# A change to a kernel

A Trainium2 kernel in raw Bass. Each change is traced through the code before it is run; then its result is given, and at the end why.

## The inputs

From the reference program:

~~~python
kernel_name = 'mk_vit_tower_cls_d1_tok_img512_r4_ab0b83'
~~~

The reference program's inputs, by name, type and shape:

~~~text
x: float32 [64, 3, 224, 224]
cls_tok: float32 [1, 1, 128]
L0_tok_conv_w: float32 [768, 128]
L0_tok_conv_b: float32 [128]
L0_tok_cls_token: float32 [1, 1, 128]
L0_tok_pos_embed: float32 [1, 197, 128]
L0_tok_ln1_w: float32 [4, 128]
L0_tok_ln1_b: float32 [4, 128]
L0_tok_qkv_w: float32 [4, 128, 384]
L0_tok_qkv_b: float32 [4, 384]
L0_tok_proj_w: float32 [4, 128, 128]
L0_tok_proj_b: float32 [4, 128]
L0_tok_ln2_w: float32 [4, 128]
L0_tok_ln2_b: float32 [4, 128]
L0_tok_fc1_w: float32 [4, 128, 256]
L0_tok_fc1_b: float32 [4, 256]
L0_tok_fc2_w: float32 [4, 256, 128]
L0_tok_fc2_b: float32 [4, 128]
L0_tok_norm_w: float32 [128]
L0_tok_norm_b: float32 [128]
L0_attn_Wq: float32 [128, 128]
L0_attn_Wk: float32 [128, 128]
L0_attn_Wv: float32 [128, 128]
L0_attn_Wo: float32 [128, 128]
L0_attn_pW1: float32 [64, 1]
L0_attn_pb1: float32 [64]
L0_attn_pW2: float32 [1, 64]
L0_attn_pb2: float32 [1]
L0_ffn_Wq: float32 [128, 1024]
L0_ffn_bq: float32 [1024]
L0_ffn_keys: float32 [8, 2, 64, 64]
L0_ffn_w_down: float32 [4096, 128]
L0_ffn_w_up: float32 [4096, 128]
~~~

## The kernel

This version passes the check below. Parts that the changes do not touch are left out, as marked.

~~~python
from contextlib import ExitStack
import concourse.bass as bass
from concourse import mybir
ALU = mybir.AluOpType
ACT = mybir.ActivationFunctionType
AX = mybir.AxisListType
F32 = mybir.dt.float32
DIM = 128
HEADS = 8
HD = DIM // HEADS
HID = 256
PATCHES = 196
TOK = PATCHES + 1
C = 99
W = 2 * C
KC = 3 * 16 * 16 // 128
G = 4
# ... lines 18 to 25 left out
class Count:
    made = []
    def __init__(self, sem, per):
        self.sem, self.per = sem, per
        Count.made.append(self)
    def after(self, it, k):
        return it * self.per + (k + 1)
def start(nc):
    with nc.Block() as block:
        @block.gpsimd
        def _(pool):
            for count in Count.made:
                pool.sem_inc(count.sem, 1)
    Count.made.clear()
def build_tower(nc, ctx, B, DEPTH, x_in, base_in, convw_in, layer_in, h, ident):
    NG = B // G
    sb = lambda name, shape: ctx.enter_context(nc.sbuf_tensor(name, shape, F32))
    sem = lambda name: ctx.enter_context(nc.semaphore(name))
    XB = 3
    with ExitStack() as c2:
        xbuf = c2.enter_context(nc.sbuf_tensor("xbuf", [128, XB, KC, W], F32))
        convw = c2.enter_context(nc.sbuf_tensor("convw", [128, KC, DIM], F32))
        base = c2.enter_context(nc.sbuf_tensor("base", [C, 2, 2, DIM], F32))
        emb = [c2.enter_context(nc.psum_tensor(f"emb{i}", [C, 2, DIM], F32)) for i in range(2)]
        x_loaded = [sem(f"x_loaded{i}") for i in range(XB)]
        consts_loaded, x_pad, emb_done, emb_taken, base_done = (
            sem(n) for n in ("consts_loaded", "x_pad", "emb_done", "emb_taken", "base_done"))
        block = c2.enter_context(nc.Block())
        @block.sync
        def _(sp):
            sp.wait_ge(x_pad, 1)
            sp.dma_start(convw[:], convw_in).then_inc(consts_loaded, 16)
            sp.dma_start(base[:], base_in).then_inc(consts_loaded, 16)
            for i in range(B):
                if i >= XB:
                    sp.wait_ge(emb_done, i - XB + 1)
                sp.dma_start(xbuf[:, i % XB, :, 0:PATCHES], x_in[i]).then_inc(x_loaded[i % XB], 16)
        @block.tensor
        def _(pe):
            pe.wait_ge(consts_loaded, 32)
            for i in range(B):
                pe.wait_ge(x_loaded[i % XB], 16 * (i // XB + 1))
                if i >= 2:
                    pe.wait_ge(emb_taken, i - 1)
                for c in range(2):
                    for k in range(KC):
                        mm = nc.tensor.matmul(emb[i % 2][:, c, :], xbuf[:, i % XB, k, c * C:c * C + C],
                                              convw[:, k, :], start=(k == 0), stop=(k == KC - 1))
                mm.then_inc(emb_done, 1)
        @block.vector
        def _(dve):
            nc.vector.memset(xbuf[:, :, :, PATCHES:W], 0.0).then_inc(x_pad, 1)
            dve.wait_ge(consts_loaded, 32)
            nc.vector.tensor_tensor(base[:, 0], base[:, 0], base[:, 1], ALU.add).then_inc(base_done, 1)
            dve.wait_ge(base_done, 1)
            for i in range(B):
                dve.wait_ge(emb_done, i + 1)
                nc.vector.tensor_tensor(h[:, i], emb[i % 2][:], base[:, 0], ALU.add).then_inc(emb_taken, 1)
    BF16 = mybir.dt.bfloat16
    NPAIR = 2
    with ExitStack() as c2:
        sb = lambda name, shape, dt=F32: c2.enter_context(nc.sbuf_tensor(name, shape, dt))
        wts = sb("wts", [128, NW])
        identb = sb("identb", [128, 128], BF16)
        stats = sb("stats", [C, 2, G, 2, 6])
        mv = sb("mv", [C, 2, G, 2, 2])
        rstd = sb("rstd", [C, 2, G, 2])
        neghalf = sb("neghalf", [C, G, 2])
        z = sb("z", [C, 2, G, 2, DIM])
        yT = sb("yT", [128, 2, G, W])
        parts = sb("parts", [128, 2, PARTS, G, W], BF16)
        rest = sb("rest", [128, 2, 2, W])
        qs = sb("qs", [STACK + PARTS, 2, HEADS, G, W], BF16)
        ks = sb("ks", [STACK + PARTS, 2, HEADS, G, W], BF16)
        vaug = sb("vaug", [C, 2, G, 2, HEADS, 32])
        negmax = sb("negmax", [C, G, 2, HEADS])
        mrest = sb("mrest", [C, 2, 2, HEADS])
        mparts = sb("mparts", [C, G, 2, PARTS, HEADS], BF16)
        mrows = sb("mrows", [PARTS * HEADS, G, W], BF16)
        probs = sb("probs", [C, 4, 2, 2, W])
        oraw = sb("oraw", [128, 2, 2, W])
        rsum = sb("rsum", [C, 2, 2, 4])
        o = sb("o", [C, G, 2, DIM])
        oT = sb("oT", [128, G, W])
        gT = sb("gT", [128, G // 2, 2, 2, W])
        PAIR = [c2.enter_context(nc.psum_tensor(f"PAIR{i}", [C, 2, 512], F32)) for i in range(NPAIR)]
# ... lines 112 to 142 stand in the diff
        assert len(uses) % 2 == 0
        place = {u: (n % 2, n // 2) for n, u in enumerate(uses)}
        fuses = [("ln1", a) for a in range(G // 2)] + [(name, a) for a in range(G // 2) for name in ("q", "k", "v")]
        fuses += [("max", j) for j in range(G)]
        fplace = {u: (n % 2, n // 2) for n, u in enumerate(fuses)}
        work_ready = [Count(sem(f"work_ready{b}"), len(uses) // 2) for b in range(2)]
        work_taken = [Count(sem(f"work_taken{b}"), len(uses) // 2) for b in range(2)]
        front_ready = [Count(sem(f"front_ready{b}"), len(fuses) // 2) for b in range(2)]
        front_taken = [Count(sem(f"front_taken{b}"), len(fuses) // 2) for b in range(2)]
        wts_loaded = sem("wts_loaded")
        filled = sem("filled")
        spare = sem("spare")
        stats_done = [Count(sem(f"stats_done{n}"), 2 * G) for n in range(2)]
        mv_done = [Count(sem(f"mv_done{n}"), 1) for n in range(2)]
        veps_done = [Count(sem(f"veps_done{n}"), 1) for n in range(2)]
        rstd_done = [Count(sem(f"rstd_done{n}"), 1) for n in range(2)]
        z_done = [Count(sem(f"z_done{n}"), G) for n in range(2)]
        bias_added = [Count(sem(f"bias_added{n}"), 1) for n in range(2)]
        high_done = Count(sem("high_done"), G)
        rest_done = Count(sem("rest_done"), G)
        mid_done = Count(sem("mid_done"), G)
        low_done = Count(sem("low_done"), G)
        stacked = [Count(sem(f"stacked{a}"), 16 * 2 * len(QPARTS)) for a in range(G // 2)]
        pair_ready = [Count(sem(f"pair_ready{b}"), 4 * G) for b in range(NPAIR)]
        pair_taken = [Count(sem(f"pair_taken{b}"), 4 * G) for b in range(NPAIR)]
        msplit = Count(sem("msplit"), G * 5)
        max_stacked = [Count(sem(f"max_stacked{j}"), 16) for j in range(G)]
        av_half = Count(sem("av_half"), G)
        rsum_done = Count(sem("rsum_done"), G)
        start(nc)
        block = c2.enter_context(nc.Block())
        def steps(eng, front, rest_of_front=None):
            with eng.Fori(0, DEPTH) as layer:
                eng.wait_ge(wts_loaded, layer * 16 + 16)
                eng.sem_inc(spare, 1)
                front(layer * (NG + 1), 0, 0)
                with eng.Fori(0, NG // 2) as pair:
                    for par in range(2):
                        g = pair * 2 + par
                        yield layer * NG + g, layer * (NG + 1) + g, g * G, (g + 1) % NG * G, par
                if rest_of_front:
                    rest_of_front(layer * (NG + 1) + NG, 0)
        def upto(eng, count, it, k):
            eng.wait_ge(count.sem, count.after(it, k))
        def ready(eng, it, *use):
            b, n = place[use]
            upto(eng, work_ready[b], it, n + 1)
            return WK[b]
        def taken(eng, it, *use):
            b, n = place[use]
            upto(eng, work_taken[b], it, n + 1)
        def free(eng, it, *use):
            b, n = place[use]
            upto(eng, work_taken[b], it, n)
            return WK[b]
        def fready(eng, f, *use):
            b, n = fplace[use]
            upto(eng, front_ready[b], f, n + 1)
            return FR[b]
        def ftaken(eng, f, *use):
            b, n = fplace[use]
            upto(eng, front_taken[b], f, n + 1)
        def ffree(eng, f, *use):
            b, n = fplace[use]
            upto(eng, front_taken[b], f, n)
            return FR[b]
        def is_fready(*use):
            return front_ready[fplace[use][0]].sem
        def is_ftaken(*use):
            return front_taken[fplace[use][0]].sem
        def is_ready(*use):
            return work_ready[place[use][0]].sem
        def is_taken(*use):
            return work_taken[place[use][0]].sem
        def seat_ready(eng, it, what, j, p):
            upto(eng, pair_ready[SEAT[what]], it, 4 * j + p + 1)
            return PAIR[SEAT[what]]
        def seat_taken(eng, it, what, j, p):
            upto(eng, pair_taken[SEAT[what]], it, 4 * j + p + 1)
        def seat_free(eng, it, what, j, p):
# ... lines 223 to 226 left out
        def _(sp):
# ... lines 228 to 240 left out
            with sp.Fori(0, DEPTH) as layer:
# ... lines 242 to 245 left out
                for j in range(EARLY):
                    stack_max(layer * (NG + 1), 0, j)
                with sp.Fori(0, NG // 2) as pair:
                    for par in range(2):
                        it = layer * NG + pair * 2 + par
                        f = layer * (NG + 1) + pair * 2 + par
                        for j in range(EARLY, G):
                            stack_max(f, par, j)
                        stack(it, f + 1, 1 - par)
                        for j in range(EARLY):
                            stack_max(f + 1, 1 - par, j)
                for j in range(EARLY, G):
# ... lines 258 to 263 left out
        def _(pe):
# ... lines 265 to 278 left out
            def front(f, piece):
                if piece == 0:
                    for a in range(G // 2):
                        turn_norm(ffree(pe, f, "ln1", a), f, 0, a, is_fready("ln1", a))
                    return
                a = piece - 1
                assert fplace["q", a][0] == fplace["ln1", a][0]
                for name, col in (("q", QW), ("k", KW)):
                    nc.tensor.matmul(ffree(pe, f, name, a)[:, 0:2 * W], wts[:, col:col + 128], yT[:, 0, 2 * a:2 * a + 2, :],
                                     start=True, stop=True).then_inc(is_fready(name, a), 1)
                rows(ffree(pe, f, "v", a), a, yT[:, 0], VW, is_fready("v", a))
            def scores(f, par, j, p):
                if p == 0 and j % 2 == 0:
                    upto(pe, stacked[j // 2], f, stacked[j // 2].per)
                ps = seat_free(pe, f, "S", j, p)
# ... lines 294 to 297 left out
                mm.then_inc(pair_ready[SEAT["S"]].sem, 1)
# ... lines 299 to 337 left out
            def layer_front(f, img, par):
                for piece in range(3):
                    front(f, piece)
                maxima(f, par, range(EARLY))
            def maxima(f, par, images):
                for j in images:
                    for p in range(4):
                        scores(f, par, j, p)
                    turn_max(f, j)
            for it, f, img, next_img, par in steps(pe, layer_front, lambda f, par: maxima(f, par, range(EARLY, G))):
                for step in plan:
                    what, a = step[0], step[1]
                    if what == "front":
                        front(f + 1, a)
                    elif what == "S":
                        scores(f, par, a, step[2])
                    elif what == "next S":
# ... lines 355 to 360 left out
                        turn(it, a)
                    elif what == "max":
                        turn_max(f, a)
                    elif what == "next max":
                        turn_max(f + 1, a)
                    elif what == "oT":
                        ps = free(pe, it, "oT", a)
                        for j in (2 * a, 2 * a + 1):
                            taken(pe, it, "turn", j)
                            for c in range(2):
                                mm = nc.tensor.transpose(ps[:, (j % 2) * W + c * C:(j % 2) * W + c * C + C], o[:, j, c, :], ident[0:C, 0:C])
                        mm.then_inc(is_ready("oT", a), 1)
                    elif what == "proj":
                        taken(pe, it, "oT", a)
                        rows(free(pe, it, "proj", a), a, oT, PW, is_ready("proj", a))
                    elif what == "ln2":
                        turn_norm(free(pe, it, "ln2", a), it, 1, a, is_ready("ln2", a))
                    elif what == "f1":
                        hh = step[2]
                        ps = free(pe, it, "f1", a, hh)
                        taken(pe, it, "ln2", a)
                        nc.tensor.matmul(ps[:, 0:2 * W], wts[:, F1W + 128 * hh:F1W + 128 * hh + 128],
                                         yT[:, 1, 2 * a:2 * a + 2, :], start=True, stop=True).then_inc(is_ready("f1", a, hh), 1)
                    elif what == "f2":
                        ps = free(pe, it, "f2", a)
                        taken(pe, it, "f1", a, 0)
                        taken(pe, it, "f1", a, 1)
                        for jj in range(2):
                            for c in range(2):
                                n = jj * 2 + c
                                for hh in range(2):
                                    mm = nc.tensor.matmul(ps[0:C, n * 128:n * 128 + 128], gT[:, a, hh, jj, c * C:c * C + C],
                                                          wts[:, F2W + 128 * hh:F2W + 128 * hh + 128],
                                                          start=(hh == 0), stop=(hh == 1))
                        mm.then_inc(is_ready("f2", a), 1)
        @block.scalar
        def _(act):
            A = nc.scalar
            def front(f, piece):
                if piece == 0:
                    for a in range(G // 2):
                        ps = fready(act, f, "ln1", a)
                        A.activation(flat(yT[:, 0, 2 * a:2 * a + 2, :]), ps[:, 0:2 * W], ACT.Identity,
                                     scale=wts[:, LN1W:LN1W + 1], bias=wts[:, LN1B:LN1B + 1]).then_inc(is_ftaken("ln1", a), 1)
                    return
                a = piece - 1
                for s in stacked:
                    upto(act, s, f, 0)
                for t, (name, b) in enumerate((("q", QB), ("k", KB))):
                    ps = fready(act, f, name, a)
                    A.activation(flat(parts[:, t, 0, 2 * a:2 * a + 2, :]), ps[:, 0:2 * W], ACT.Identity,
                                 bias=wts[:, b:b + 1]).then_inc(high_done.sem, 1)
            def copy_max(f, j):
                ps = fready(act, f, "max", j)
                upto(act, max_stacked[j], f, 0)
                A.copy(mrows[:, j].rearrange("p (q w) -> p q w", q=2),
                       ps[:].bitcast(BF16)[0:PARTS * HEADS, 0:200].rearrange("p (q w) -> p q w", q=2)[:, :, 0:C]
                       ).then_inc(is_ftaken("max", j), 1)
            def layer_front(f, img, par):
                for piece in range(3):
                    front(f, piece)
                for j in range(EARLY):
                    copy_max(f, j)
            def rest_of_front(f, par):
                for j in range(EARLY, G):
                    copy_max(f, j)
            for it, f, img, next_img, par in steps(act, layer_front, rest_of_front):
                for i in range(G + 1):
                    for p in range(4):
                        if i < G:
                            ps = seat_ready(act, it, "ST", i, p)
                            if i >= 1 and p == 0:
                                upto(act, av_half, it, i)
                            if i >= 1 and p == 2:
                                ready(act, it, "av", i - 1, 0)
                            A.activation(probs[:, p].rearrange("p h k w -> p h (k w)"), ps[:, :, 0:2 * W], ACT.Exp,
                                         scale=float(HD) ** -0.5).then_inc(pair_taken[SEAT["ST"]].sem, 1)
                        if p == 0 and i >= 1:
                            ps = ready(act, it, "av", i - 1, 0)
                            if i >= 3:
# ... lines 441 to 450 stand in the diff
                for a in range(G // 2):
                    ps = ready(act, it, "ln2", a)
                    A.activation(flat(yT[:, 1, 2 * a:2 * a + 2, :]), ps[:, 0:2 * W], ACT.Identity,
                                 scale=wts[:, LN2W:LN2W + 1], bias=wts[:, LN2B:LN2B + 1]).then_inc(is_taken("ln2", a), 1)
                    for hh in range(2):
                        ps = ready(act, it, "f1", a, hh)
                        A.activation(flat(gT[:, a, hh]), ps[:, 0:2 * W], ACT.Gelu,
                                     bias=wts[:, F1B + hh:F1B + hh + 1]).then_inc(is_taken("f1", a, hh), 1)
                for j in range(EARLY):
                    copy_max(f + 1, j)
        @block.vector
        def _(dve):
            V = nc.vector
            V.memset(ks[STACK:STACK + PARTS], 1.0).then_inc(filled, 1)
            V.memset(vaug[:, :, :, :, :, 0:HD + 1], 1.0).then_inc(filled, 1)
            V.memset(vaug[:, :, :, :, :, HD + 1:32], 0.0).then_inc(filled, 1)
            V.tensor_copy(identb[:], ident[:]).then_inc(filled, 1)
            def statistics(it, img, n):
                for j in range(G):
                    for c in range(2):
                        V.bn_stats(stats[:, n, j, c, :], h[:, img + j, c, :]).then_inc(stats_done[n].sem, 1)
                upto(dve, stats_done[n], it, 2 * G)
                dve.sem_inc(spare, 1)
                for j in range(G):
                    for c in range(2):
                        agg = V.bn_aggr(mv[:, n, j, c, :], stats[:, n, j, c, :])
                agg.then_inc(mv_done[n].sem, 1)
            def normalise(it, img, n):
                upto(dve, rstd_done[n], it, 1)
                for j in range(G):
                    for c in range(2):
                        zz = V.tensor_scalar(z[:, n, j, c, :], h[:, img + j, c, :], mv[:, n, j, c, 0:1],
                                             rstd[:, n, j, c:c + 1], ALU.subtract, ALU.mult)
                    zz.then_inc(z_done[n].sem, 1)
            def front(f, par, a):
                pair = slice(2 * a, 2 * a + 2)
                for t, (name, b) in enumerate((("q", QB), ("k", KB))):
                    n = 2 * a + t
                    upto(dve, high_done, f, n + 1)
                    ps = FR[fplace[(name, a)][0]]
                    part = lambda i: flat(parts[:, t, i, pair, :])
                    rs = flat(rest[:, t])
                    V.scalar_tensor_tensor(rs, ps[:, 0:2 * W], wts[:, b:b + 1], part(0), ALU.add, ALU.subtract
                                           ).then_inc(is_ftaken(name, a), 1)
                    ftaken(dve, f, name, a)
                    V.tensor_copy(part(1), rs).then_inc(mid_done.sem, 1)
                    upto(dve, mid_done, f, n + 1)
                    V.tensor_tensor(part(2), rs, part(1), ALU.subtract).then_inc(low_done.sem, 1)
                    upto(dve, low_done, f, n + 1)
                ps = fready(dve, f, "v", a)
                for jj in range(2):
                    vv = V.tensor_tensor(
                        vaug[:, par, 2 * a + jj, :, :, 0:HD],
                        ps[0:C, jj * 256:jj * 256 + 256].rearrange("p (n h e) -> p n h e", n=2, h=HEADS),
                        wts[0:C, VB:VB + 128].rearrange("p (n h e) -> p n h e", n=1, h=HEADS).to_broadcast([C, 2, HEADS, HD]),
                        ALU.add)
                vv.then_inc(is_ftaken("v", a), 1)
            def layer_front(f, img, par):
                statistics(f, img, 0)
                normalise(f, img, 0)
                for a in range(G // 2):
# ... lines 512 to 519 stand in the diff
                                    axis=AX.X, op=ALU.max, negate=True).then_inc(pair_taken[SEAT["S"]].sem, 1)
            def rest_of_front(f, par):
                for j in range(EARLY, G):
                    maxima(f, j)
            def add_to_h(it, img, name, n, a):
                if a == 0:
                    upto(dve, bias_added[n], it, 1)
                ps = ready(dve, it, name, a)
                hp = h[:, bass.ds(img + 2 * a, 2), :, :].rearrange("p i c d -> p (i c d)")
# ... lines 529 to 537 stand in the diff
                        taken(dve, it, "turn", i - 1)
                    ps = ready(dve, it, "turn", i)
                    pv = ps[0:C, :].rearrange("p (n e) -> p n e", e=32)
                    V.reciprocal(rsum[:].rearrange("p q h g -> p (q h g)"), pv[:, :, HD]).then_inc(rsum_done.sem, 1)
                    upto(dve, rsum_done, it, i + 1)
# ... lines 543 to 557 stand in the diff
                    add_to_h(it, img, "f2", 1, a)
                taken(dve, it, "f2", G // 2 - 1)
                dve.sem_inc(spare, 1)
        @block.gpsimd
        def _(pool):
            P = nc.gpsimd
            P.memset(neghalf[:], -0.5).then_inc(filled, 1)
            P.memset(rstd[:], 0.0).then_inc(filled, 1)
            pool.wait_ge(filled, 6)
            def deviations(it, n):
                upto(pool, mv_done[n], it, 1)
                pool.sem_inc(spare, 1)
                P.tensor_scalar(rstd[:, n], mv[:, n, :, :, 1], EPS, None, ALU.add).then_inc(veps_done[n].sem, 1)
                upto(pool, veps_done[n], it, 1)
                P.tensor_tensor(rstd[:, n], rstd[:, n], neghalf[:], ALU.pow).then_inc(rstd_done[n].sem, 1)
            def add_bias(img, n, col):
                pool.sem_inc(spare, 1)
                hp = h[:, bass.ds(img, G), :, :].rearrange("p i c d -> p (i c) d")
                P.tensor_tensor(hp, hp, wts[0:C, col:col + 128].rearrange("p (n d) -> p n d", n=1)
                                .to_broadcast([C, 2 * G, DIM]), ALU.add).then_inc(bias_added[n].sem, 1)
            def split_max(f, j):
                seat_taken(pool, f, "S", j, 3)
                pool.sem_inc(spare, 1)
                m = negmax[:, j]
                for n, op in enumerate((lambda: P.tensor_copy(mparts[:, j, :, 0], m),
                                        lambda: P.tensor_tensor(mrest[:, 0], m, mparts[:, j, :, 0], ALU.subtract),
                                        lambda: P.tensor_copy(mparts[:, j, :, 1], mrest[:, 0]),
                                        lambda: P.tensor_tensor(mrest[:, 1], mrest[:, 0], mparts[:, j, :, 1], ALU.subtract),
                                        lambda: P.tensor_copy(mparts[:, j, :, 2], mrest[:, 1]))):
                    op().then_inc(msplit.sem, 1)
                    upto(pool, msplit, f, 5 * j + n + 1)
                    pool.sem_inc(spare, 1)
            def layer_front(f, img, par):
                deviations(f, 0)
                for j in range(EARLY):
                    split_max(f, j)
            def rest_of_front(f, par):
                for j in range(EARLY, G):
                    split_max(f, j)
# ... lines 597 to 604 stand in the diff
                add_bias(img, 1, F2B)
                split_max(f + 1, 1)
def build_norm(nc, B, normw_in, cls_in, h):
    with ExitStack() as ctx:
        sb = lambda name, shape: ctx.enter_context(nc.sbuf_tensor(name, shape, F32))
        sem = lambda name: ctx.enter_context(nc.semaphore(name))
        wb = sb("norm_wb", [C, 2, DIM])
        stats = sb("n_stats", [C, G, 2, 6])
        mv = sb("n_mv", [C, G, 2, 2])
        rstd = sb("n_rstd", [C, G, 2])
        neghalf = sb("n_neghalf", [C, G, 2])
        z = sb("n_z", [C, 2, G, 2, DIM])
        loaded, spare, filled, cls_stored = sem("norm_loaded"), sem("n_spare"), sem("n_filled"), sem("cls_stored")
        stats_done = Count(sem("n_stats_done"), 2 * G)
        mv_done = Count(sem("n_mv_done"), 1)
        veps_done = Count(sem("n_veps_done"), 1)
        rstd_done = Count(sem("n_rstd_done"), 1)
        z_done = Count(sem("n_z_done"), 1)
        scaled = Count(sem("n_scaled"), 1)
        shifted = Count(sem("n_shifted"), 1)
        start(nc)
        block = ctx.enter_context(nc.Block())
        @block.sync
        def _(sp):
            sp.dma_start(wb[:], normw_in).then_inc(loaded, 16)
            sp.wait_ge(shifted.sem, shifted.after(B // G, 0))
            sp.dma_start(h[C - 1:C, :, 1, :], cls_in).then_inc(cls_stored, 16)
            sp.wait_ge(cls_stored, 16)
        @block.vector
        def _(dve):
            dve.wait_ge(loaded, 16)
            with dve.Fori(0, B // G) as it:
                for j in range(G):
                    for c in range(2):
                        nc.vector.bn_stats(stats[:, j, c, :], h[:, it * G + j, c, :]).then_inc(stats_done.sem, 1)
                dve.wait_ge(stats_done.sem, stats_done.after(it, 2 * G))
                dve.sem_inc(spare, 1)
                for j in range(G):
                    for c in range(2):
                        agg = nc.vector.bn_aggr(mv[:, j, c, :], stats[:, j, c, :])
                agg.then_inc(mv_done.sem, 1)
                dve.wait_ge(rstd_done.sem, rstd_done.after(it, 1))
                for j in range(G):
                    for c in range(2):
                        zz = nc.vector.tensor_scalar(z[:, 0, j, c, :], h[:, it * G + j, c, :], mv[:, j, c, 0:1],
                                                     rstd[:, j, c:c + 1], ALU.subtract, ALU.mult)
                zz.then_inc(z_done.sem, 1)
                dve.wait_ge(z_done.sem, z_done.after(it, 1))
                row = lambda n: wb[:, n:n + 1, :].to_broadcast([C, 2 * G, DIM])
                nc.vector.tensor_tensor(z[:, 1].rearrange("p j c d -> p (j c) d"), z[:, 0].rearrange("p j c d -> p (j c) d"),
                                        row(0), ALU.mult).then_inc(scaled.sem, 1)
                dve.wait_ge(scaled.sem, scaled.after(it, 1))
                nc.vector.tensor_tensor(h[:, bass.ds(it * G, G), :, :].rearrange("p j c d -> p (j c) d"),
                                        z[:, 1].rearrange("p j c d -> p (j c) d"), row(1), ALU.add).then_inc(shifted.sem, 1)
        @block.gpsimd
        def _(pool):
            nc.gpsimd.memset(neghalf[:], -0.5).then_inc(filled, 1)
            pool.wait_ge(filled, 1)
            with pool.Fori(0, B // G) as it:
                pool.wait_ge(mv_done.sem, mv_done.after(it, 1))
                pool.sem_inc(spare, 1)
                nc.gpsimd.tensor_scalar(rstd[:], mv[:, :, :, 1], EPS, None, ALU.add).then_inc(veps_done.sem, 1)
                pool.wait_ge(veps_done.sem, veps_done.after(it, 1))
                nc.gpsimd.tensor_tensor(rstd[:], rstd[:], neghalf[:], ALU.pow).then_inc(rstd_done.sem, 1)
AQ, AK, AV, AO = 0, 128, 256, 384
AMASK = 640
ANW = 648
TOPK = W // 10
SEG = 2 * HEADS
def build_attention(nc, B, attw_in, h, ident):
    with ExitStack() as ctx:
        sb = lambda name, shape: ctx.enter_context(nc.sbuf_tensor(name, shape, F32))
        sem = lambda name: ctx.enter_context(nc.semaphore(name))
        wts = sb("a_wts", [128, ANW])
        stats = sb("a_stats", [C, 2, 6])
        mv = sb("a_mv", [C, 2, 2])
        rstd = sb("a_rstd", [C, 2])
        neghalf = sb("a_neghalf", [C, 2])
        z = sb("a_z", [C, 2, DIM])
        zT = sb("a_zT", [128, W])
# ... lines 685 to 694 left out
        oT = sb("a_oT", [128, 2, W])
# ... lines 696 to 733 left out
        def upto(eng, count, n, k):
            eng.wait_ge(count.sem, count.after(n, k))
        @block.sync
        def _(sp):
            sp.dma_start(wts[:], attw_in).then_inc(loaded, 16)
        @block.tensor
        def _(pe):
            def front(n):
                upto(pe, z_done, n, 1)
                upto(pe, k_taken, n, 0)
                for c in range(2):
                    mm = nc.tensor.transpose(z_ps[:, c * C:c * C + C], z[:, c, :], ident[0:C, 0:C])
                mm.then_inc(z_turned.sem, 1)
                upto(pe, zT_done, n, 1)
                upto(pe, v_taken, n, 0)
                nc.tensor.matmul(q_ps, wts[:, AQ:AQ + 128], zT[:], start=True, stop=True).then_inc(q_ready.sem, 1)
                nc.tensor.matmul(k_ps, wts[:, AK:AK + 128], zT[:], start=True, stop=True).then_inc(k_ready.sem, 1)
                upto(pe, q_taken, n, 1)
                upto(pe, k_taken, n, 1)
                for hd in range(HEADS):
                    if hd >= 2:
                        upto(pe, mag_done, n, hd - 1)
                    for c in range(2):
                        mm = nc.tensor.matmul(SC[hd % 2][:, c * W:c * W + W], qm[:, hd, c * C:c * C + C], kT[:],
                                              start=True, stop=True)
                    mm.then_inc(scores_ready.sem, 1)
# ... lines 760 to 780 left out
            def back(n, par):
# ... lines 782 to 791 left out
                for c in range(2):
                    for half in range(2):
                        mm = nc.tensor.matmul(PR[:, c * 128:c * 128 + 128], oT[:, half, c * C:c * C + C],
# ... lines 795 to 798 left out
            for n in range(2):
                front(n)
                values(n)
            with steps(pe) as it:
                for par in range(2):
                    n = it * 2 + par
                    front(n + 2)
# ... lines 806 to 808 left out
        def _(act):
            def front(n, par):
                upto(act, z_turned, n, 1)
                upto(act, v_ready, n, 0)
                nc.scalar.copy(zT[:], z_ps).then_inc(zT_done.sem, 1)
                upto(act, q_ready, n, 1)
                for hd in range(HEADS):
                    cp = nc.scalar.activation(qm[:, hd], q_ps, ACT.Identity, scale=wts[:, AMASK + hd:AMASK + hd + 1])
                cp.then_inc(q_taken.sem, 1)
                upto(act, k_ready, n, 1)
                nc.scalar.copy(kT[:], k_ps).then_inc(k_taken.sem, 1)
# ... lines 820 to 830 left out
            def back(n):
# ... lines 832 to 839 left out
                nc.scalar.copy(oT[:].rearrange("p k w -> p (k w)"), OT[:, 0:2 * W]).then_inc(oT_taken.sem, 1)
            act.wait_ge(loaded, 16)
            act.wait_ge(filled, 2)
            for n in range(2):
                front(n, n)
                magnitudes(n, n)
                values(n, n)
            with steps(act) as it:
                for par in range(2):
                    n = it * 2 + par
                    front(n + 2, par)
# ... lines 851 to 856 left out
        def _(dve):
# ... lines 858 to 933 left out
        def _(pool):
# ... lines 935 to 960 left out
TK = 8
# ... lines 962 to 965 left out
def build_ffn(nc, B, ffnq_in, ffnk_in, ffnb_in, iota_in, wdown_in, wup_in, h, ident):
# ... lines 967 to 970 left out
    for g, (t0, t1) in enumerate(GROUPS):
        for t in range(t0, t1, UNIT):
            units.append((g, t, min(t + UNIT, t1)))
    per_group = [sum(1 for u in units if u[0] == g) for g in range(len(GROUPS))]
    with ExitStack() as ctx:
# ... lines 976 to 993 left out
        pairs = sb("f_pairs", [C, SEG, TK, TK])
# ... lines 995 to 1043 left out
        def upto(eng, count, it, k):
            eng.wait_ge(count.sem, count.after(it, k))
# ... lines 1046 to 1056 left out
        with ExitStack() as c2:
# ... lines 1058 to 1063 left out
            def _(sp):
# ... lines 1065 to 1071 left out
            def _(pe):
# ... lines 1073 to 1084 left out
            def _(dve):
# ... lines 1086 to 1102 left out
        def _(pe):
# ... lines 1104 to 1169 left out
        def _(act):
# ... lines 1171 to 1195 left out
        def _(dve):
# ... lines 1197 to 1234 left out
            def key_numbers(fr):
# ... lines 1236 to 1238 left out
                mark(V.tensor_tensor(pairs[:],
                                     top[:, :, 0, :].rearrange("p s (a o) -> p s a o", o=1).to_broadcast([C, SEG, TK, TK]),
                                     top[:, :, 1:2, :].to_broadcast([C, SEG, TK, TK]), ALU.add))
            def best_pairs(fr):
                met(fr)
                V.tensor_copy(topf[:], topi[:])
                for s in range(SEG):
                    last = V.max(best[:, s, :], pairs[:, s].rearrange("p a b -> p (a b)"))
                mark(last)
            def pair_numbers(fr):
                met(fr)
                V.tensor_tensor(ex[:, 0], best[:], best[:, :, 0:1].to_broadcast([C, SEG, TK]), ALU.subtract).then_inc(diff_done.sem, 1)
                for s in range(SEG):
                    last = V.max_index(besti[:, s, :], best[:, s, :], pairs[:, s].rearrange("p a b -> p (a b)"))
# ... lines 1253 to 1366 left out
        def _(pool):
# ... lines 1368 to 1395 left out
def build(nc, B, DEPTH, x_in, base_in, convw_in, layer_in, ident_in, normw_in, cls_in, attw_in, ffnq_in, ffnk_in, ffnb_in, iota_in, wdown_in, wup_in, out, stage=9):
    with ExitStack() as ctx:
# ... lines 1398 to 1400 left out
        with nc.Block() as block:
            @block.sync
            def _(sp):
# ... lines 1404 to 1412 left out
        with ExitStack() as c2:
# ... lines 1414 to 1416 left out
            def _(sp):
# ... lines 1418 to 1485 left out
~~~

## The check

Each version is built for the chip and then run in the instruction-level simulator with its race detector on. The run must end, and the outputs must be finite and agree with the reference within bounds. A version can fail by a data race, a semaphore race, a deadlock, NaN or inf, wrong values, a read of memory that it has not written, or a refusal by the build. The simulator fills memory that was never written with NaN and refuses most reads of bytes that still belong to an earlier tile. The race detector takes semaphore waits and drains, with what follows from them, as order. Queue order serves between TensorE's matmuls and transposes, except in the row-tile case below; on another engine it does not order a compute instruction's write after an earlier compute instruction's read, whatever the distance. It also counts as data races, when nothing orders them, two engines on one PSUM bank and 32-partition quadrant, reads included; two matmuls from different row tiles of one tiling mode into one bank and quadrant; and two Pool instructions in which different Q7 cores both read or both write the same 16 partitions, the cores being counted from each operand's start partition. A wait on an engine's compute instruction covers its earlier compute instructions. Most reads of SBUF or PSUM bytes last written under another tensor's name are refused, padding included.

## Change 1, to the kernel above

~~~diff
--- before.py
+++ after.py
@@ -112,31 +112,31 @@
         FR = [c2.enter_context(nc.psum_tensor(f"FR{i}", [128, 512], F32)) for i in range(2)]
         WK = [c2.enter_context(nc.psum_tensor(f"WK{i}", [128, 512], F32)) for i in range(2)]
         EARLY = 2
-        FRONT_AT = (1, 2, 3)
+        FRONT_AT = {(2, 2): 0, (3, 0): 1, (3, 3): 2}
         plan = []
         late = [("S", j, p) for j in range(EARLY, G) for p in range(4)]
         for i in range(G + 1):
             for p in range(4):
-                plan += [late.pop(0) for _ in range(2) if late]
+                plan += [late.pop(0)] if late else []
                 if i < G:
                     plan.append(("ST", i, p))
                 if p == 0 and i >= 1:
                     plan.append(("av", i - 1, 1))
-                if p in (1, 3) and i == 1:
-                    plan.append(("max", EARLY + p // 2))
+                if p == 1 and i in (1, 2):
+                    plan.append(("max", EARLY + i - 1))
                 if p == 2 and i < G:
                     plan.append(("av", i, 0))
                 if p == 3 and i >= 1:
                     plan.append(("turn", i - 1))
-            if i in FRONT_AT:
-                plan.append(("front", FRONT_AT.index(i)))
+                if (i, p) in FRONT_AT:
+                    plan.append(("front", FRONT_AT[i, p]))
+        after = [("next S", j, p) for j in range(EARLY) for p in range(4)]
         for a in range(G // 2):
-            plan += [("oT", a), ("proj", a)]
+            plan += [("oT", a), after.pop(0), ("proj", a)]
+        plan += [after.pop(0), after.pop(0)]
         for a in range(G // 2):
-            plan += [("next S", a, p) for p in range(4)] if a == 0 else []
-            plan += [("ln2", a), ("f1", a, 0), ("f1", a, 1)]
-        plan += [("next S", 1, p) for p in range(4)] + [("next max", 0)]
-        plan += [("f2", a) for a in range(G // 2)] + [("next max", 1)]
+            plan += [("ln2", a), after.pop(0), ("f1", a, 0)] + ([after.pop(0)]) + [("f1", a, 1)]
+        plan += [("next max", 0), ("f2", 0), ("f2", 1), ("next max", 1)]
         assert EARLY == 2 and G == 4
         SEAT = {"S": 0, "ST": 1}
         uses = [u for u in plan if u[0] not in ("S", "ST", "front", "max", "next S", "next max") and not (u[0] == "av" and u[2] == 1)]
@@ -441,10 +441,10 @@
                                 ready(act, it, "turn", i - 3)
                             A.copy(oraw[:, (i - 1) % 2].rearrange("p h w -> p (h w)"), ps[:, 0:2 * W]
                                    ).then_inc(is_taken("av", i - 1, 0), 1)
-                        if p in (1, 3) and i == 1:
-                            copy_max(f, EARLY + p // 2)
-                    if i in FRONT_AT:
-                        front(f + 1, FRONT_AT.index(i))
+                        if p == 1 and i in (1, 2):
+                            copy_max(f, EARLY + i - 1)
+                        if (i, p) in FRONT_AT:
+                            front(f + 1, FRONT_AT[i, p])
                 for a in range(G // 2):
                     ps = ready(act, it, "oT", a)
                     A.copy(flat(oT[:, 2 * a:2 * a + 2, :]), ps[:, 0:2 * W]).then_inc(is_taken("oT", a), 1)
@@ -512,8 +512,8 @@
                     front(f, par, a)
                 for j in range(EARLY):
                     maxima(f, j)
-            def maxima(f, j):
-                for p in range(4):
+            def maxima(f, j, pairs=range(4)):
+                for p in pairs:
                     ps = seat_ready(dve, f, "S", j, p)
                     V.tensor_reduce(negmax[:, j, :, 2 * p:2 * p + 2].rearrange("p q h -> p h q"),
                                     ps[:, :, 0:2 * W].rearrange("p h (q k) -> p h q k", q=2)[:, :, :, 0:TOK],
@@ -529,9 +529,9 @@
                 V.tensor_tensor(hp, hp, ps[0:C, :], ALU.add).then_inc(is_taken(name, a), 1)
             for it, f, img, next_img, par in steps(dve, layer_front, rest_of_front):
                 dve.sem_inc(spare, 1)
-                for j in range(EARLY, G):
-                    maxima(f, j)
+                maxima(f, 2)
                 statistics(f + 1, next_img, 0)
+                maxima(f, 3)
                 normalise(f + 1, next_img, 0)
                 for i in range(G):
                     if i >= 1:
@@ -543,15 +543,15 @@
                     V.tensor_tensor(o[:, i].rearrange("p q (h e) -> p (q h) e", e=HD), pv[:, :, 0:HD],
                                     rsum[:].rearrange("p q h (g o) -> p (q h g) o", o=1).to_broadcast([C, 2 * HEADS, HD]),
                                     ALU.mult).then_inc(is_taken("turn", i), 1)
-                    for a in range(G // 2):
-                        if i + 1 == FRONT_AT[a + 1]:
-                            front(f + 1, 1 - par, a)
+                    if i in (1, 2):
+                        front(f + 1, 1 - par, i - 1)
                 for a in range(G // 2):
+                    maxima(f + 1, 0, [a])
                     add_to_h(it, img, "proj", 0, a)
                 taken(dve, it, "proj", G // 2 - 1)
                 dve.sem_inc(spare, 1)
                 statistics(it, img, 1)
-                maxima(f + 1, 0)
+                maxima(f + 1, 0, [2, 3])
                 normalise(it, img, 1)
                 maxima(f + 1, 1)
                 for a in range(G // 2):
@@ -597,8 +597,9 @@
             for it, f, img, next_img, par in steps(pool, layer_front, rest_of_front):
                 upto(pool, z_done[0], f, G)
                 add_bias(img, 0, PB)
-                rest_of_front(f, par)
+                split_max(f, 2)
                 deviations(f + 1, 0)
+                split_max(f, 3)
                 deviations(it, 1)
                 split_max(f + 1, 0)
                 upto(pool, z_done[1], it, G)
~~~

### Trace

1. The diff, hunk by hunk.
 - Plan: `FRONT_AT` becomes a dict of (i, p) to piece. Late S goes one per slot. `max` 3 moves from (1,3) to (2,1), and `max` 2 stays at (1,1). The eight `next S` steps are spread over oT/proj/ln2/f1. This touches PAIR0, FR0/FR1, WK0/WK1 and their counts.
 - ACT: `copy_max` and `front` follow the new slots (mrows, yT, parts).
 - DVE `maxima` gains `pairs`.
 - DVE start: maxima 2, statistics, maxima 3, normalise. This touches negmax, stats and mv.
 - DVE fronts run at i = 1, 2. Maxima p = 0, 1 of f+1 precede the proj adds, and p = 2, 3 follow statistics.
 - Pool: `deviations(f + 1, 0)` moves between `split_max` 2 and 3.

2. The new plan, unrolled.
 - i=0: S20 ST00, S21 ST01, S22 ST02 av00, S23 ST03.
 - i=1: S30 ST10 av(0,1), S31 ST11 max2, S32 ST12 av10, S33 ST13 turn0.
 - i=2: ST20 av(1,1), ST21 max3, ST22 av20 front0, ST23 turn1.
 - i=3: ST30 av(2,1) front1, ST31, ST32 av30, ST33 turn2 front2.
 - i=4: av(3,1), turn3.
 - Tail: oT0 n00 proj0 oT1 n01 proj1 n02 n03, ln2_0 n10 f1_00 n11 f1_01, ln2_1 n12 f1_10 n13 f1_11, max0' f2_0 f2_1 max1'.
 - Python evaluates each list left to right, and the pops are 2+2+4 = 8, so `after` empties exactly. All eight late steps are popped by i=1.

3. Does `uses` change its numbering? The order is av0 av1 turn0 av2 turn1 av3 turn2 turn3 oT0 proj0 oT1 proj1 ln2_0 f1_00 f1_01 ln2_1 f1_10 f1_11 f2_0 f2_1. That is 20 entries, even, 10 per bank, and the same as before. `fuses` is a fixed list: 12 entries, ln1_0/q0/v0/k1/max0/max2 on bank 0 and ln1_1/k0/q1/v1/max1/max3 on bank 1. The issue order must still match it. PE issues max2, max3, then front0 (ln1), front1 (q0 k0 v0), front2 (q1 k1 v1), then max0', max1'. The order matches, so every `after(it, n)` target keeps its meaning.

4. Does ACT match PE slot by slot? ACT reaches `copy_max(f, 2)` after exp(1,1), and PE issues max2 after ST11. `copy_max(f, 3)` follows exp(2,1), and max3 follows ST21. Front0 follows exp(2,2), front1 follows exp(3,0) and the av2 copy, and front2 follows exp(3,3). At (3,0) the av2 copy needs `ready(... "av", 2, 0)`; PE has av(2,1) before front1. It also needs turn0, issued at (1,3). No ACT wait points past its PE producer.

5. Can PE stop inside front1? v0 is bank 0, n=2, so it needs `front_taken[0]` to include q0. DVE increments that in `front(f + 1, 1 - par, 0)` at i=1, after turn1's work. PE issues turn1 at (2,3), before front1 at (3,0). DVE then waits `high_done`, which ACT gives at its own front1 from q0, already issued. For front2, v1 needs q1 taken, by DVE at i=2 after turn2. PE issues turn2 at (3,3) just before front2, and ACT's front2 needs only q1 and k1. Neither blocks.

6. Do the maxima and Pool form a cycle at the group's start? S30 needs S23 taken; DVE's `maxima(f, 2)` is first. S31 needs S30 taken, behind `statistics(f + 1, next_img, 0)`, whose only wait is on DVE's own `stats_done`. PE max2 at (1,1) needs Pool's `split_max(f, 2)`, gated by S23 taken. Pool then runs deviations on `mv_done[0]`, given before maxima 3. `split_max(f, 3)` needs S33 taken, and S33 at (1,3) precedes max3 at (2,1). `normalise` waits rstd, which Pool gives before split 3. ST20 and ST30 come after max2 and max3, so their max rows can be stacked first.

7. Tail trips. n00 needs S33 taken and the stacked rows of images 0 and 1, which come from DVE's completed fronts. DVE waits n00, reduces, then adds proj0, and PE's order is n00, proj0. Next come n01 and proj1. n02 needs n01 taken, done before add proj1. n03 needs n02 taken, which follows `statistics(it, img, 1)`, free of PE waits. ln2_0 needs z of n=1. DVE reaches `normalise(it, img, 1)` after p = 3, issued as n03 before ln2_0. Its rstd comes from `deviations(it, 1)`, ahead of `split_max(f + 1, 0)` on Pool. n11 needs n10 taken, by `maxima(f + 1, 1)` after normalise. ln2_1 and f1_01 need only completed z and ACT. `next max` 1 needs Pool past z_done[1] and the bias, as available then. The tail closes.

8. Does early reuse race?
 - negmax[:, 0] of f+1 is written from n00. Its last reader, Pool's split of f, is behind `msplit`, which PE's turn_max must have before transposing mparts. n00 follows that, and DVE waits on n00.
 - mparts[:, 0] is rewritten after S(0,3) of f+1 is taken, so after the PE transpose.
 - mrest is shared by the splits; each op ends in an `msplit` wait, so deviations between them reorder nothing.
 - mv[:, 0] and stats[:, 0]: `statistics(f + 1)` now precedes maxima 3 but still follows maxima 2. PE produced those scores after waiting z of f, so normalise's reads are ordered.
 - z[:, 0] is rewritten after maxima 2 and 3, later than PE's turn_norm of f.
 - yT[:, 0] is rewritten by ACT after front0's ln1 transposes, and PE completes matmuls in program order per the Trainium skill's TensorE page.

9. PSUM conflicts. PAIR takes 4 banks, FR 2, WK 2: eight in all. Each S writes PAIR0 only after `seat_free`, and DVE reads after `seat_ready`. DVE's two interleaved reads, PAIR0 then WK, touch a bank PE has handed over. FR banks pass between ACT and DVE through the same counts, in chain order, so no wait can be met by a different increment.

10. Layer ends. For the last group f+1 = layer*(NG+1)+NG. The unchanged `rest_of_front` does images 2 and 3 on PE, ACT, DVE and Pool with `pairs` defaulted to four. Counts per f total 16 S, 12 FR and 20 msplit, so the next layer starts level. The body of SP's `stack` is left out. Its call order (max 2, max 3, stack, next max 0, 1) still matches the ACT order.

11. Forecast: the riskiest new access is DVE's reduction of n00 into negmax before the proj add. It is closed by `seat_ready` on scores PE issues after the previous turn_max and before proj0. No cycle, race or miscount is found; the residue is the unseen waits in `stack`. The version should pass.

Verdict before the run: it passes the check (chance of passing: 88 in 100).

### Result

The version passed the check.

## Why change 1 passed

A near version deadlocked:

~~~text
DeadlockException: Deadlock detected!
simulate(): machine quiescent with 7 timeline(s) still parked — deadlock:
  Core 0: PE waits for ACT, ACT waits for PE.
  The program has branches, so an instruction said to be still to come may never run.
  Core 0: PE is stuck at I-1890 (RegisterAlu, just before kernel.py:270): front_taken1 (Sem116) is 6 and must be >= 7. ACT I-2899 (Activation, kernel.py:403) adds 1 on each pass of its loop, and ACT is stuck in that loop at I-3011; 17 more instructions would add to it.
[cut]
~~~

From that version to this one:

~~~diff
--- before.py
+++ after.py
@@ -113,5 +113,5 @@
         WK = [c2.enter_context(nc.psum_tensor(f"WK{i}", [128, 512], F32)) for i in range(2)]
         EARLY = 2
-        FRONT_AT = (1, 2, 3)
+        FRONT_AT = {(2, 2): 0, (3, 0): 1, (3, 3): 2}
         plan = []
         late = [("S", j, p) for j in range(EARLY, G) for p in range(4)]
@@ -129,6 +129,6 @@
                 if p == 3 and i >= 1:
                     plan.append(("turn", i - 1))
-            if i in FRONT_AT:
-                plan.append(("front", FRONT_AT.index(i)))
+                if (i, p) in FRONT_AT:
+                    plan.append(("front", FRONT_AT[i, p]))
         after = [("next S", j, p) for j in range(EARLY) for p in range(4)]
         for a in range(G // 2):
@@ -444,6 +444,6 @@
                         if p == 1 and i in (1, 2):
                             copy_max(f, EARLY + i - 1)
-                    if i in FRONT_AT:
-                        front(f + 1, FRONT_AT.index(i))
+                        if (i, p) in FRONT_AT:
+                            front(f + 1, FRONT_AT[i, p])
                 for a in range(G // 2):
                     ps = ready(act, it, "oT", a)
@@ -544,7 +544,6 @@
                                     rsum[:].rearrange("p q h (g o) -> p (q h g) o", o=1).to_broadcast([C, 2 * HEADS, HD]),
                                     ALU.mult).then_inc(is_taken("turn", i), 1)
-                    for a in range(G // 2):
-                        if i + 1 == FRONT_AT[a + 1]:
-                            front(f + 1, 1 - par, a)
+                    if i in (1, 2):
+                        front(f + 1, 1 - par, i - 1)
                 for a in range(G // 2):
                     maxima(f + 1, 0, [a])
~~~

The tight place is the hand-over of the FR banks from layer image maxima to the next front. `fplace` puts ln1_1, k0, q1, v1, max1 and max3 on bank 1, six per front, so `ffree(pe, f, "ln1", a)` for a = 1 in `front(f + 1, 0)` waits until max3 of f has been taken. With f = 0 the target is 1 * 6 + 0 + 1 = 7.

The near version had already moved `("max", 3)` to i = 2, p = 1, but `FRONT_AT = (1, 2, 3)` still put front 0 at the end of i = 1. `start` gives 1 and ln1_1, k0, q1, v1 and max1 give 5, which is the printed 6 against 7. The missing increment is ACT's `copy_max` of max3, whose transpose PE would issue only after the front it is stuck in. ACT in turn waits for PE.

Here `FRONT_AT = {(2, 2): 0, (3, 0): 1, (3, 3): 2}`, tested inside the p loop on both PE and ACT, puts front 0 one slot after max3, so issue order again equals `fuses` order. The DVE hunk leaves its fronts at i = 1 and 2. The kernel before the change was protected by having both maxima at i = 1, ahead of front 0. The deciding rule is in the code: each bank's uses must be issued in `fuses` order, and the message confirms it.

On a chip. No chip run of this version is shown, and a pass in the simulator leaves that open.

The trace in hindsight. The forecast was right. Step 3 decided it: "PE issues max2, max3, then front0 (ln1)" against the fixed `fuses` list is exactly the order that the near version broke. Steps 4 and 5 carried it through ACT and DVE. Recounted: 8 late and 8 next S pops, 20 `uses`, 12 `fuses`, 20 msplit per front. Step 11 named the negmax reduction as the riskiest access, while the near run shows that the FR order was the tighter place. Steps 6, 7 and 10 rested partly on the left-out bodies of `stack` and `stack_max`; the pass settles those waits for the simulator.

To carry over. When steps of a static schedule that share rotating PSUM banks are moved, write out the new issue order across iterations and compare it with the fixed list that numbers the counts; a use issued ahead of its listed predecessor on the same bank makes the issuing engine wait for itself.
